# A change to a kernel

A Trainium2 kernel in raw Bass. Each change is traced through the code before it is run; then its result is given, and at the end why.

## The inputs

From the reference program:

~~~python
kernel_name = 'mk_gnn_ffn_d1_gnn_r8_d37eb0'
~~~

The reference program's inputs, by name, type and shape:

~~~text
x: float32 [6250, 256]
src: int32 [100000]
dst: int32 [100000]
L0_gnn_W1: float32 [512, 256]
L0_gnn_g1: float32 [512]
L0_gnn_b1: float32 [512]
L0_gnn_W2: float32 [256, 512]
L0_gnn_g2: float32 [256]
L0_gnn_b2: float32 [256]
L0_ffn_W1: float32 [256, 1024]
L0_ffn_b1: float32 [1024]
L0_ffn_Wg: float32 [1024, 8]
L0_ffn_bg: float32 [8]
L0_ffn_Wd: float32 [8, 1024, 256]
L0_ffn_bd: float32 [8, 256]
~~~

## The kernel

This version passes the check below. Parts that the changes do not touch are left out, as marked.

~~~python
from contextlib import ExitStack
import concourse.bass as bass
from concourse import mybir
F32, F16, I32, F32R = mybir.dt.float32, mybir.dt.float16, mybir.dt.int32, mybir.dt.float32r
I16, U8 = mybir.dt.int16, mybir.dt.uint8
ACT = mybir.ActivationFunctionType
ALU = mybir.AluOpType
AX = mybir.AxisListType
P = 128
N, C, IC, HID, NEXP, NE = 6250, 256, 512, 1024, 8, 100000
EPS = 1e-5
NT = -(-N // P)
NP_ = NT * P
LAST = N - (NT - 1) * P
KC, KI, KH = C // P, IC // P, HID // P
# ... lines 16 to 19 left out
PACK = 3
BASEONE, SHIFT = float(1 << 15), 8
ROUND = float(3 << 22)
ROLES = 3
SPAN = ((0, 2 * NT), (NT, 4 * NT), (3 * NT, 5 * NT))
# ... lines 25 to 30 left out
DENSE = (29, 30)
LAG = (3, 1)
NADJ = max(DENSE)
NG = NT - DENSE[0]
NBUILT = NT - NADJ
# ... lines 36 to 42 left out
PARTS = (6, 6, 5)
PT = len(PARTS)
BT = max(PARTS)
GR = 6
GOR = 4
# ... lines 48 to 50 left out
ROW = 8
PHASES = P // ROW
EW = 800
EPAD = EW * P
PHASE_ROWS = EPAD // P + 1
# ... lines 56 to 59 left out
T1SCALE = 2048.0
# ... lines 61 to 68 left out
def gnn_ffn_kernel(nc, x, src, dst, w1t, g1, b1, w2t, g2, b2, fw1, fb1, fwg, fbg, fwd, fbd, out, upto=99):
    with ExitStack() as ctx:
# ... lines 71 to 85 left out
        def at(name, off, shape, dt):
            return nc.alloc_sbuf_tensor_at(name, shape, dt, offset=base + off)
        R1, R2, R3, R4, R5 = 0, 52224, 102400, 152576, 177664
        END = 229368 - base
        m.at = at
        m.r1, m.r2, m.r3, m.r4, m.r5 = R1, R2, R3, R4, R5
        m.x = at("x_sb", R2, [P, NT, C], F32)
        m.table1 = at("table1", R1, [P, NT, 2 * C], F16)
# ... lines 94 to 100 stand in the diff
        m.oh_x = at("oh_x", R3 + 54016, [P, XT, P], F16)
        m.wd_at, m.rows_at = R1, R1 + 4 * NEXP * KH * C
        m.ff_at = m.rows_at + 50976
# ... lines 104 to 106 left out
        m.w1 = at("fw1_parts", m.ff_at, [P, W1ITEMS, 2, 512], F16)
        m.end = END
        take = Place(m, R5)
# ... lines 110 to 112 left out
        m.tile_tab = m.at("tile_tab", take.next, [P, 2, 64], I32)
        m.gsrc = small("gsrc", [NG, TPG], I32)
        m.gloc = small("gloc", [NG, TPG], F32)
        m.id32 = small("id32", [P], F32)
# ... lines 117 to 121 left out
        m.disP, m.rstd = m.roots[:, 0, :], m.roots[:, 1, :]
# ... lines 123 to 146 left out
        assert spare.next <= R5
# ... lines 148 to 150 left out
        m.stats2 = m.at("stats2", R5 + take.next - R5 - KI * NSB * 24, [P, KC, NT, 6], F32)
        m.work = take.next
        m.ps = ctx.enter_context(nc.psum_tensor("ps", [P, 8, 512], F32))
        m.src_pad = nc.dram_tensor("src_pad", [EPAD], I32, kind="Internal").ap()
        m.dst_pad = nc.dram_tensor("dst_pad", [EPAD], I32, kind="Internal").ap()
        m.edge_rows = nc.dram_tensor("edge_rows", [NROWS, P], I32, kind="Internal").ap()
        m.xn_dram = nc.dram_tensor("xn_dram", [NP_, 2 * C], F16, kind="Internal").ap()
# ... lines 158 to 164 stand in the diff
        args = Names()
        args.x, args.src, args.dst, args.out = x, src, dst, out
        args.w1t, args.g1, args.b1, args.w2t, args.g2, args.b2 = w1t, g1, b1, w2t, g2, b2
        args.fw1, args.fb1, args.fwg, args.fbg, args.fwd, args.fbd = fw1, fb1, fwg, fbg, fwd, fbd
        m.agg = aggregate_tensors(m)
        m.w1_raw, m.s_w1raw = at("w1_raw", R3, [P, KC, IC], F32), m.middle_sem("d_raw")
# ... lines 171 to 187 left out
        self.m, self.next = m, start
# ... lines 189 to 196 left out
def back_slot(i):
    return -i % 3
# ... lines 199 to 201 left out
    for _ in range(3):
        link(dve.tensor_tensor(t, y, y, ALU.mult))
        link(dve.scalar_tensor_tensor(t, t, -0.5, v, ALU.mult, ALU.mult))
        last = dve.scalar_tensor_tensor(y, t, 1.5, y, ALU.add, ALU.mult)
# ... lines 206 to 210 left out
def prepare(nc, m, a):
    SEG, SIGNS = 200, 8
    NS = EW // SEG
# ... lines 214 to 220 left out
    at = lambda name, off, shape, dt: m.at(name, off, shape, dt)
# ... lines 222 to 231 left out
    take = Place(m, m.r3 + 37632)
# ... lines 233 to 237 left out
    take = Place(m, m.r1 + 31232)
# ... lines 239 to 243 left out
    take = Place(m, m.work)
# ... lines 245 to 250 left out
    sel, firstm = take("sel", [P, WJ], F32), take("firstm", [P, NADJ + 1, 2], F32)
# ... lines 252 to 259 left out
    nth, lidx, gcol = take("nth", [P, NR], F32), take("lidx", [P, NR], I32), take("gcol", [P, NR], F32)
    squares, tmp = take("squares", [P, 2, NT], F32), take("rs_tmp", [P, 2, NT], F32)
# ... lines 262 to 268 stand in the diff
    s_edges, s_lrow = m.sem("a_edges"), m.sem("a_lrow")
    s_xa, s_xb, s_xtail, s_shift, s_xn, s_par = (S("a_" + n) for n in ("xa", "xb", "xtail", "shift", "xn", "par"))
    s_first, s_firstm, s_deg, s_wa, s_bs, s_rowi = (S("a_" + n) for n in ("first", "firstm", "deg", "wa", "bs", "rowi"))
    s_bc, s_col, s_idx, s_lidx, s_lsp, s_lT, s_gl = (S("a_" + n) for n in ("bc", "col", "idx", "lidx", "lsp", "lT", "gl"))
    s_over, s_overs, s_gcol, s_levels = S("a_over"), S("a_overs"), S("a_gcol"), S("a_levels")
    s_scale, s_hi, s_lo, s_out, s_gsrc = S("a_scale"), S("a_hi"), S("a_lo"), S("a_out"), S("a_gsrc")
# ... lines 275 to 289 left out
    def sync(sp):
        rows = lambda of, p0, p1: of[p0 * EW:p1 * EW].rearrange("(p n) -> p n", n=EW)
        before = lambda p0, p1: bass.AP(a.dst.tensor, p0 * EW - SEG, [[EW, p1 - p0], [1, SEG]])
# ... lines 293 to 310 left out
        to = bass.AP(m.edge_rows.tensor, P, [[EW, P], [PHASE_ROWS * P - ROW, PHASES], [1, EW]])
        sp.dma_start(to, words[:, :].unsqueeze(1).to_broadcast([P, PHASES, EW])).then_inc(s_rows, 16)
        scales[0](sp)
        sp.dma_start(m.dst_pad.rearrange("(p n) -> p n", n=EW), dst_e[:, SEG:]).then_inc(s_kept, 16)
        sp.dma_start(m.src_pad.rearrange("(p n) -> p n", n=EW), src_i[:, :]).then_inc(s_kept, 16)
        scales[6](nc, sp)
# ... lines 317 to 322 stand in the diff
        sp.wait_ge(s_par, 64)
        sp.wait_ge(s_kept, 32)
    def scalar(act):
        act.wait_ge(s_nodeh, 1)
        n = 0
        for t0, t1 in SEARCH:
            for t in range(t0, t1):
# ... lines 330 to 332 left out
                act.activation(signs[:, n % SIGNS, :], m.ps[:, NEAR[n % 4], 0:SEG], ACT.Sign, bias=nodeh[:, t:t + 1], scale=-1.0,
# ... lines 334 to 336 left out
        act.activation(m.bstart[:, :], m.ps[:, 6, 0:NT + 1], ACT.Copy).then_inc(s_bs, 1)
        def normalise(g):
            t0, t1 = STORES[g]
            for i in range(t0 + BY_DVE, t1):
                last = act.activation(m.x[:, i, :], m.x[:, i, :], ACT.Identity, bias=shift[:, i:i + 1], scale=gain[:, i:i + 1])
            last.then_inc(s_xn, 1)
        act.wait_ge(s_shift, 1)
        normalise(0)
        act.wait_ge(s_kept, 32)
        act.wait_ge(s_rows, 16)
# ... lines 347 to 352 stand in the diff
                act.activation(planes[b // 2][:, j0:j1, :], m.ps[:, KBANK[b], 0:(j1 - j0) * WP].rearrange("e (k p) -> e k p", p=WP), ACT.Copy).then_inc(s_keys, 1)
            if g == WEIGHTS:
# ... lines 355 to 359 left out
            act.wait_ge(s_xd, g + 1)
            act.wait_ge(s_xn, g + 1)
            act.activation(m.table1[:, t0:t1, :C], m.x[:, t0:t1, :], ACT.Copy).then_inc(s_hi, 1)
# ... lines 363 to 365 left out
        act.activation(m.gloc[:, :, :].rearrange("p g j -> p (g j)"), m.ps[:, 5, 0:NL], ACT.Copy).then_inc(s_gl, 1)
    def gpsimd(pool):
# ... lines 368 to 389 left out
        pool.iota(w5[:, :], [[WIN, WJ]], base=NBUILT * P + WIN // 2, channel_multiplier=HALF, allow_small_or_imprecise_dtypes=True).then_inc(s_const, 1)
# ... lines 391 to 411 left out
        for j in range(WJ):
            pool.indirect_dma_start(edges[:, j, :], None, m.edge_rows,
                                    bass.IndirectOffsetOnAxis(ap=wrow[:, j:j + 1], axis=0)).then_inc(s_edges, 16)
# ... lines 415 to 418 left out
        for c in range(NR):
            pool.indirect_dma_start(lrow[:, c, :], None, m.edge_rows,
                                    bass.IndirectOffsetOnAxis(ap=lidx[:, c:c + 1], axis=0)).then_inc(s_lrow, 16)
        pool.wait_ge(s_gsrc, 1)
        pool.wait_ge(s_out, 16 * len(STORES))
    def tensor(pe):
# ... lines 425 to 469 left out
            last = pe.matmul(m.ps[:, 7, 8 + 2 * c:10 + 2 * c], pick[:, c * P:(c + 1) * P], col[:, :], start=True, stop=True)
        last.then_inc(s_idx, 1)
# ... lines 472 to 477 stand in the diff
        for b in range(2 * PACK):
            j0, j1 = KPART[b % 2]
            if b >= 2:
                pe.wait_ge(s_lowf, b // 2)
            for j in range(j0, j1):
                ins = pe.transpose(m.ps[:, KBANK[b], (j - j0) * WP:(j - j0 + 1) * WP], (keyw, chunkf, lowf)[b // 2][:, j, :], m.id32[:WP, :WP])
# ... lines 484 to 489 stand in the diff
                for c in range(NR):
                    pe.transpose(m.ps[:, 4, c * P:(c + 1) * P], lsrc[:, c, :], m.id32[:, :])
                    last = pe.transpose(m.ps[:, 5, c * P:(c + 1) * P], lloc[:, c, :], m.id32[:, :])
                last.then_inc(s_lT, 1)
            build_group(pe, m, n)
    def vector(dve):
# ... lines 496 to 500 left out
        dve.memset(m.agg.oh_r[96:P, :, :, :], 1.0)
# ... lines 502 to 538 left out
        wide = lambda k, n: head_f[:, k, :].unsqueeze(2).to_broadcast([P, NS, n])
        dve.tensor_tensor(oh_l[:, :, :], wide(0, P), m.iota_r[:, :].unsqueeze(1).to_broadcast([P, NS, P]), ALU.is_equal).then_inc(s_oh, 1)
        high = m.iota_k[:, 0:NT].unsqueeze(1).to_broadcast([P, NS, NT])
        dve.tensor_tensor(oh_h[:, :, :], wide(1, NT), high, ALU.is_equal).then_inc(s_oh, 1)
        dve.tensor_tensor(below[:, :, :], wide(1, NT), high, ALU.is_lt).then_inc(s_oh, 1)
# ... lines 544 to 570 left out
        for s in range(2):
            half = slice(HALF * s, HALF * (s + 1))
            dve.tensor_copy(firstm[half, :, s], first[half, NBUILT:]).then_inc(s_firstm, 1)
# ... lines 574 to 602 left out
        dve.sem_inc(s_shift, 1)
# ... lines 604 to 620 left out
        dve.tensor_scalar(m.levels[0:1, 0:1], m.ps[:1, 2, 100:101], 1.0, 1.0, ALU.min, ALU.add).then_inc(s_levels, 1)
        by_half = lambda t: t[:, :, :].rearrange("e j (k h) -> e j k h", h=2)
        dve.wait_ge(s_edges, 16 * WJ)
        dve.tensor_tensor(keyw[:, :, :], halves_of(edges[:, :, :])[:, :, :, 1], w5[:, :].unsqueeze(2).to_broadcast([WP, WJ, P]), ALU.subtract).then_inc(s_keyw, 1)
# ... lines 625 to 628 left out
        for i in range(len(STORES) + 1):
            if i < len(STORES):
                for t in range(STORES[i][0], STORES[i][0] + BY_DVE):
                    last = dve.tensor_scalar(m.x[:, t, :], m.x[:, t, :], gain[:, t:t + 1], shift[:, t:t + 1], ALU.mult, ALU.add)
                last.then_inc(s_xd, 1)
# ... lines 634 to 655 left out
            if i in HOTS:
                dve.wait_ge(s_keys, 2 * PACK)
# ... lines 658 to 665 left out
        for piece in range(NPIECE):
# ... lines 667 to 672 left out
def store_table(sp, m, table, t0, t1, s_out):
    sp.dma_start(m.table_dram[t0 * P:t1 * P, :].rearrange("(t p) c -> p t c", p=P), table[:, t0:t1, :]).then_inc(s_out, 16)
class Plan:
    def __init__(self, second):
        self.nd = DENSE[second]
        self.ng = NT - self.nd
        self.dense = range(self.ng, NT)
        self.nbat = self.ng * PT
        self.blk0, self.gb0 = second * DENSE[0], second * NG
# ... lines 682 to 686 left out
    def finished(self, i):
        return [n // PT for n in self.batches(i) if n % PT == PT - 1]
def built_order():
    order, at, extra = [], [], list(range(NBUILT, NG))
# ... lines 691 to 696 left out
ORDER, PLACE = built_order()
def groups_of(step):
    if step < 0:
        return range(0)
    return range(min(GPB + AHEAD * step, GPB * NADJ), min(GPB + AHEAD * (step + 1), GPB * NADJ))
# ... lines 702 to 707 stand in the diff
assert all(not len(groups_of(i)) or groups_of(i).start >= GPB * (PLACE[i] + 1) for i in range(DENSE[0]))
assert all(groups_of(i).stop <= GPB * (PLACE[i] + 3) for i in range(DENSE[0]))
def window(w):
    half, j = divmod(w, WJ)
    return half, j, min(WIN, P - WIN * w)
def at_spot(groups, g):
    return [groups[SPOTS.index(g)]] if g in SPOTS and SPOTS.index(g) < len(groups) else []
# ... lines 715 to 721 stand in the diff
    a.idl = take("x_idl", [P, P], F16)
    a.src, a.dst = take("x_src", [P, XT], I32), take("x_dst", [P, XT], I32)
    a.loc, a.base = take("x_loc", [P, XT], F32), take("x_base", [P, 1], F32)
    a.dis, a.item = take("x_dis", [P, 1], F32), take("x_item", [P, 1], F32)
    a.blk, a.prev, a.own = take("x_blk", [P, 1], F32), take("x_prev", [P, 1], F32), take("x_own", [P, 1], F32)
    a.at, a.at_i, a.blk_i = take("x_at", [P, 1], F32), take("x_at_i", [1, 1], I32), take("x_blk_i", [1, 1], I32)
    a.cnt, a.cnt_i, a.end = take("x_cnt", [P, NT], F32), take("x_cnt_i", [P, NT], I32), take("x_end", [P, 2, NT], F32)
    a.first, a.sel, a.pick = take("x_first", [P, NT], F32), take("x_sel", [P, NT], F32), take("x_pick", [P, NT], F32)
    a.tmp = m.tmp_d
    assert take.next <= m.r5 + PACK * WJ * WP * 4
    take = Place(m, x_at)
    a.raw, a.parts, a.xshift = take("cv_raw", [P, RAWR, 512], F32), m.at("cv_parts", m.r5, [P, PARTR, 1024], F16), a.pick
    a.s_raw, a.s_put = [m.sem(f"cv_raw{q}") for q in range(RAWR)], [m.sem(f"cv_put{q}") for q in range(PARTR)]
    a.s_xs, a.s_cvhi, a.s_cvlo, a.s_zero = m.sem("cv_xs"), m.sem("cv_hi"), m.sem("cv_lo"), m.sem("cv_zero")
    a.s_abs, a.s_tail = m.sem("cv_abs"), m.sem("cv_tail")
# ... lines 737 to 743 stand in the diff
    a.s_goh, a.s_gused = S("agg_goh"), S("agg_gused")
    a.s_ghi, a.s_gev, a.s_gtp, a.s_gout = S("agg_ghi"), S("agg_gev"), S("agg_gtp"), S("agg_gout")
# ... lines 746 to 749 left out
def convert(m, a, args):
    parts = lambda n: a.parts[:, (n - NABS) % PARTR, :]
    raw = lambda n: a.raw[:, n % RAWR, :]
    def kind(n):
# ... lines 754 to 761 left out
    def load(sp, n):
# ... lines 763 to 768 left out
        if what == "abs":
            k, q = divmod(i, NEXP // 2)
            from_, to = args.fwd[2 * q:2 * q + 2, k * P:(k + 1) * P, :].rearrange("e p c -> p e c"), raw(n).rearrange("p (e c) -> p e c", c=C)
        elif what == "x":
            if i < XITEMS - 1:
                from_, to = args.x[2 * i * P:2 * (i + 1) * P, :].rearrange("(t p) c -> p t c", p=P), raw(n).rearrange("p (t c) -> p t c", c=C)
            else:
                sp.wait_ge(a.s_zero, 2)
                from_, to = args.x[(NT - 1) * P:N, :], raw(n)[:LAST, 0:C]
        elif what == "w1":
            k, half = divmod(i, 2)
            from_, to = args.fw1[k * P:(k + 1) * P, half * 512:(half + 1) * 512], raw(n)
        else:
            e, k = divmod(i, KH // 2)
            from_, to = args.fwd[e, 2 * k * P:2 * (k + 1) * P, :].rearrange("(t p) c -> p t c", p=P), raw(n).rearrange("p (t c) -> p t c", c=C)
        sp.dma_start(to, from_).then_inc(a.s_raw[n % RAWR], 16)
    def store(sp, n):
# ... lines 786 to 789 left out
        if what == "x":
            k = min(2, NT - 2 * i)
            to = m.xn_dram[2 * i * P:(2 * i + k) * P, :].rearrange("(t p) c -> p t c", p=P)
            from_ = parts(n)[:, 0:512 * k].rearrange("p (t c) -> p t c", c=512)
        else:
            to, from_ = (m.w1_dram if what == "w1" else m.wd_dram)[i, :, :], parts(n)
        sp.dma_start(to, from_).then_inc(a.s_put[(n - NABS) % PARTR], 16)
    def high(act, n):
# ... lines 798 to 804 left out
        if what == "x":
# ... lines 806 to 813 left out
            act.activation(parts(n)[:, 0:512 * k].rearrange("p (t h c) -> p t h c", h=2, c=C)[:, :, 0, :],
                           raw(n)[:, 0:C * k].rearrange("p (t c) -> p t c", c=C), ACT.Copy).then_inc(a.s_cvhi, 1)
        elif what == "w1":
            if i == 0:
                act.wait_ge(m.s_powers, 1)
            act.activation(parts(n)[:, 0:512], raw(n), ACT.Copy, scale=m.w1_scale[:, 0:1]).then_inc(a.s_cvhi, 1)
        else:
            k = i % (KH // 2)
            for t in range(2):
                last = act.activation(parts(n)[:, t * C:(t + 1) * C], raw(n)[:, t * C:(t + 1) * C], ACT.Copy,
                                      scale=m.alpha[:, 2 * k + t:2 * k + t + 1])
# ... lines 825 to 855 left out
def span(w):
    c0, c1 = SPAN[w % ROLES]
    last = WIN * (w % ROLES) + window(w)[2] - 1
    return c0, min(c1, (last // PACK + 1) * NT)
def one_hots(dve, m, n):
# ... lines 861 to 865 left out
    for i in windows_of(g):
        half, j, _ = window(i)
        w, (c0, c1) = 2 * (k - NBUILT) + half, span(i)
        dve.tensor_scalar(a.oh_r[some, n % OHR, i % ROLES, :], m.iota_r[some, :], m.keyrem[some, 1, j, w:w + 1], None, ALU.is_equal)
        last = dve.tensor_scalar(a.oh_k[some, n % OHR, i % ROLES, 0:c1 - c0], m.iota_k[some, c0:c1], m.keyrem[some, 0, j, w:w + 1],
                                 m.keyrem[some, 2, j, w:w + 1], ALU.is_equal, ALU.mult)
    last.then_inc(a.s_oh, 1)
def build_group(pe, m, n):
# ... lines 874 to 877 left out
    bank, made = m.ps[:, n % 3, :], 0
    for i in windows_of(g):
        rows, keys, (c0, c1) = a.oh_r[:, n % OHR, i % ROLES, :], a.oh_k[:, n % OHR, i % ROLES, :], span(i)
        if made > c0:
            pe.matmul(bank[:, c0:made], rows, keys[:, 0:made - c0], start=False, stop=True)
        last = pe.matmul(bank[:, made:c1], rows, keys[:, made - c0:c1 - c0], start=True, stop=i == windows_of(g)[-1])
        made = c1
    last.then_inc(a.s_build, 1)
def keep_built(act, m, n):
    a = m.agg
    q, g = divmod(n, GPB)
    if g == 0 and q >= 3:
        act.wait_ge(a.s_kept[q % 3], 16 * NPIECE * (q // 3))
    act.wait_ge(a.s_build, n + 1)
# ... lines 892 to 907 stand in the diff
    if g == 0 and q > 1:
        self_loops(dve, m, q - 1, 2)
# ... lines 910 to 913 left out
def aggregate(nc, m, args, second, table, agg, dis, lead=None):
    a = m.agg
    p = Plan(second)
    nd, ng, nbat, blk0, bat0, gb0, batches, finished = p.nd, p.ng, p.nbat, p.blk0, p.bat0, p.gb0, p.batches, p.finished
# ... lines 918 to 933 left out
    def again(eng, before, each, after=None):
# ... lines 935 to 941 left out
    def stats(dve, b):
        n = P if b < NT - 1 else LAST
        for h in range(KC):
            last = dve.bn_stats(m.stats2[:, h, b, :], agg[:, h, b * P:b * P + n])
        last.then_inc(a.s_stats, 1)
    def gather_one_hots(dve, n):
        if bat0 + n >= GOR:
            dve.wait_ge(a.s_gused, bat0 + n - GOR + 1)
        g, part = divmod(n, PT)
        for j in range(PARTS[part]):
            last = dve.tensor_scalar(m.oh_g[:, n % GOR, j, :], m.iota_r[:, :],
                                     m.gloc[:, g, part * BT + j:part * BT + j + 1], None, ALU.is_equal)
# ... lines 954 to 962 stand in the diff
                                 ALU.mult, ALU.add).then_inc(a.s_gev, 1)
    def v_main(dve):
        if second:
            cv_first(dve)
        for k in range(nd + 2):
            mine = batches(k - 1)
            groups = groups_of(k - 1) if not second else ()
            for g in range(STEPS):
# ... lines 971 to 973 left out
                if not second and k == LASTLOOP and g == STEPS - 1:
# ... lines 975 to 986 left out
                if second and g == 11:
                    if 0 <= k - 3:
                        dve.wait_ge(a.s_dout, blk0 + k - 2)
                        stats(dve, p.dense[k - 3])
                    for q in finished(k - 3):
                        dve.wait_ge(a.s_gout, gb0 + q + 1)
# ... lines 993 to 995 left out
        if second:
            dve.wait_ge(a.s_dout, blk0 + nd)
            stats(dve, p.dense[nd - 1])
            for q in finished(nd - 1):
                dve.wait_ge(a.s_gout, gb0 + q + 1)
                stats(dve, q)
    def v_again(dve):
        def before():
# ... lines 1004 to 1008 left out
            dve.wait_ge(a.s_dout, blk0 + nd)
            dve.wait_ge(a.s_gout, gb0 + ng)
# ... lines 1011 to 1021 left out
            for k in range(6):
                of, to, by = a.end[:, k % 2, :], a.end[:, 1 - k % 2, :], 1 << k
                dve.tensor_copy(to[:, 0:by], of[:, 0:by]).then_inc(a.x_end, 1)
                link(dve.tensor_tensor(to[:, by:NT], of[:, by:NT], of[:, 0:NT - by], ALU.add))
                dve.wait_ge(a.x_end, 6 * second + k + 1)
# ... lines 1027 to 1067 left out
        again(dve, before, each, after if second else None)
    def gather_batch(pe, n):
        g, part = divmod(n, PT)
        acc = m.ps[:, 5 + g % 2, :]
        if part == 0:
            if gb0 + g >= 2:
                pe.wait_ge(a.s_gev, gb0 + g - 1)
            pe.matmul(acc, m.id16[:, :], table[:, g, :], start=True, stop=False)
        pe.wait_ge(a.s_gat[n % GR], landed[n % GR] + in_slot(n))
        pe.wait_ge(a.s_goh, bat0 + n + 1)
        for j in range(PARTS[part]):
# ... lines 1079 to 1106 stand in the diff
                else:
                    pe.wait_ge(a.s_loop, NPIECE * (PLACE[i] + 1))
                    adj = m.adj[:, PLACE[i] % 3, :, :]
            mine = batches(i)
            groups = groups_of(i) if not second else ()
# ... lines 1112 to 1119 stand in the diff
                if c == 30 and i in TURNS:
                    TURNS[i](pe)
                if c in (6, 22, 38) and (6, 22, 38).index(c) < len(mine):
                    gather_batch(pe, mine[(6, 22, 38).index(c)])
# ... lines 1124 to 1130 stand in the diff
                last.then_inc(a.s_dense, 1)
    def t_again(pe):
        def each(it):
# ... lines 1134 to 1138 left out
            pe.matmul(m.ps[:, 3, :], a.idl[:, :], table[:, bass.ds(b, 1), :].rearrange("p a c -> p (a c)"), start=True, stop=False)
            for j in range(XT):
                last = pe.matmul(m.ps[:, 3, :], m.oh_x[:, j, :], m.xrows[:, j, :], start=False, stop=j == XT - 1)
            last.then_inc(a.x_mm, 1)
            pe.wait_ge(a.x_tmp, it + 1)
            for h in range(KC):
# ... lines 1145 to 1154 stand in the diff
    def a_out(act, b, at, s_tp, n, s_out):
        act.wait_ge(s_tp, n)
        act.activation(agg[:, :, b * P:(b + 1) * P], m.ps[:, 7, at:at + C].rearrange("p (h d) -> p h d", h=KC),
                       ACT.Copy).then_inc(s_out, 1)
    def a_main(act):
# ... lines 1160 to 1174 stand in the diff
                if g in (8, 9, 11, 12):
                    j = (8, 9, 11, 12).index(g)
                    for n in items(k)[j:j + 1]:
                        cv_high(act, n)
    def p_main(pool):
        if second:
            for sem in m.middle:
                pool.sem_clear(sem)
        for n in range(nbat):
            g, part = divmod(n, PT)
            if bat0 + n >= GR:
                pool.wait_ge(a.s_gused, bat0 + n - GR + 1)
            for j in range(PARTS[part]):
                pool.indirect_dma_start(m.grows[:, n % GR, j, :], None, m.table_dram,
                                        bass.IndirectOffsetOnAxis(ap=m.gsrc[:, g, part * BT + j:part * BT + j + 1], axis=0)
                                        ).then_inc(a.s_gat[n % GR], 16)
    def p_again(pool):
        def each(it):
            pool.wait_ge(a.x_idx, it * 32 + 32)
            pool.sem_inc(a.x_seen, 1)
            for j in range(XT):
# ... lines 1196 to 1214 stand in the diff
                            cv_load(sp, n + RAWR)
# ... lines 1216 to 1225 stand in the diff
                    sp.wait_ge(a.s_dense, 1 + max(i for i in range(nd) if PLACE[i] % 3 == 0))
                    sp.dma_start(m.w1_raw[:, :, :], args.w1t.rearrange("(k p) f -> p k f", p=P)).then_inc(m.s_w1raw, 16)
    def s_again(sp):
        def each(it):
# ... lines 1230 to 1232 left out
            for to, pad in ((a.src, m.src_pad), (a.dst, m.dst_pad)):
                sp.dma_start(to[:, :], pad[bass.ds(at, XT * P)].rearrange("(p j) -> p j", j=XT)).then_inc(a.x_idx, 16)
        again(sp, lambda: None, each)
    with nc.Block(no_gpsimd_drain=True) as block:
        @block.vector
        def _(dve):
# ... lines 1239 to 1243 left out
        def _(pe):
# ... lines 1245 to 1249 left out
        def _(act):
# ... lines 1251 to 1254 left out
        def _(pool):
# ... lines 1256 to 1260 left out
        def _(sp):
# ... lines 1262 to 1271 left out
def linear(nc, m, a):
    take = Place(m, m.work)
# ... lines 1274 to 1280 left out
    take = Place(m, m.r4)
# ... lines 1282 to 1285 left out
    S = m.middle_sem
# ... lines 1287 to 1315 left out
    with nc.Block(no_gpsimd_drain=True) as block:
        @block.sync
        def _(sp):
            sp.dma_start(raw2[:, :, :], a.w2t.rearrange("(k p) c -> p k c", p=P)).then_inc(s_raw2, 16)
            for t0, t1 in STORES:
                sp.wait_ge(s_tlo, t1 + 4)
                store_table(sp, m, m.table2, t0, t1, s_out)
                if t1 * P >= NP_ // 2 > t0 * P:
                    for k in range(2):
                        sp.dma_start(m.adj[:, back_slot(k), :, :], m.adj_dram[k, :, :, :]).then_inc(m.agg.s_back[back_slot(k)], 16)
            sp.wait_ge(s_out, 16 * len(STORES))
        @block.gpsimd
        def _(pool):
# ... lines 1329 to 1338 left out
            def step(i, q, k, n):
# ... lines 1340 to 1344 left out
                pool.tensor_copy(four(h_hi, q), h_all[:, :, :, bass.ds(i * P, P)]).then_inc(s_hhi, 1)
            walk2(pool, step)
        @block.vector
        def _(dve):
# ... lines 1349 to 1394 left out
            def split(i, q, n):
# ... lines 1396 to 1398 left out
                dve.tensor_tensor(four(h_lo, q), h_all[:, :, :, bass.ds(i * P, P)], four(h_hi, q).bitcast(F32), ALU.subtract).then_inc(s_split, 1)
# ... lines 1400 to 1413 left out
        def _(act):
            act.sem_inc(s_h, 4)
            act.wait_ge(s_raw, 16)
            def w_high(q):
                f0, f1 = HALVES[q]
                act.activation(w_hi[:, :, f0:f1], raw[:, :, f0:f1], ACT.Copy).then_inc(s_whi, 1)
            def high(s, par):
                act.wait_ge(s_mm, 2 * s + 2)
                act.activation(u_hi[:, par, :, :], m.agg1[:, :, cols1(s)], ACT.Copy).then_inc(s_uhi, 1)
            def evacuate(s, par):
                for q in range(2):
                    act.wait_ge(s_mm, 2 * s + (q + 1 + 4))
                    act.activation(h_of[q][:, :, cols1(s)], m.ps[:, 4 * par + 2 * q:4 * par + 2 * q + 2, 0:SB], ACT.Copy).then_inc(s_h, 1)
# ... lines 1427 to 1444 left out
            def table_high(i, bank):
                act.wait_ge(s_mm2, i + (1 + 2))
                act.activation(m.table2[:, bass.ds(i, 1), :C].rearrange("p a c -> p (a c)"), m.ps[:, bank, 0:C], ACT.Copy,
                               scale=m.dis2[:, bass.ds(i, 1)]).then_inc(s_thi, 1)
# ... lines 1449 to 1461 left out
        def _(pe):
# ... lines 1463 to 1496 left out
def finish_gnn(nc, m, a):
# ... lines 1498 to 1501 left out
    take = Place(m, m.work)
# ... lines 1503 to 1507 left out
    S = m.sem
# ... lines 1509 to 1513 left out
    done = [-(-(t0 + k) // 2) for t0, k in groups]
# ... lines 1515 to 1517 left out
    def sync(sp):
# ... lines 1519 to 1528 left out
        for q in range(len(groups) - RG):
            sp.wait_ge(s_x1, done[q])
            load(q + RG)
            if q == 3:
                sp.dma_start(gw.wg_raw[:, :, :], a.fwg.rearrange("(k p) e -> p k e", p=P)).then_inc(gw.s_par, 16)
                sp.dma_start(gw.bg[:, :], bass.AP(a.fbg.tensor, 0, [[0, P], [1, NEXP]])).then_inc(gw.s_par, 16)
        sp.dma_start(m.w1[:, :, :, :].rearrange("p n h c -> p n (h c)"), m.w1_dram.rearrange("n p f -> p n f")).then_inc(gw.s_w1, 16)
        sp.wait_ge(s_h, len(pairs))
    def gpsimd(pool, beside):
# ... lines 1538 to 1540 left out
        pool.tensor_tensor(rs2[:, :], ve2[:, :], mh[:, :KC], ALU.pow).then_inc(s_rs, 1)
# ... lines 1542 to 1547 left out
    def vector(dve, beside):
# ... lines 1549 to 1553 left out
        dve.scalar_tensor_tensor(ve2[:, :], e2[:, 0:1].to_broadcast([P, KC]), EPS, mv2[:, :, 1], ALU.mult, ALU.add).then_inc(s_ve, 1)
# ... lines 1555 to 1605 left out
    def scalar(act, beside):
# ... lines 1607 to 1612 left out
        def normalise(q):
            t0, k = groups[q]
            act.wait_ge(s_shift3, q + 1)
            for i in range(t0, t0 + k):
                act.activation(m.rows[:, i, 0:C], m.rows[:, i, 0:C], ACT.Identity, bias=shift3[:, i:i + 1], scale=rs3[:, i:i + 1]).then_inc(m.s_normed, 1)
# ... lines 1618 to 1627 left out
    def tensor(pe, beside):
        for g, (t0, k) in enumerate(pairs):
# ... lines 1630 to 1635 left out
            for i in range(k):
                acc = m.ps[:, g % 4, i * C:(i + 1) * C]
# ... lines 1638 to 1651 left out
def ffn_bounds(m, a):
    raw = m.at("w1f_abs", m.r1 + 20480, [P, KC, HID], F32)
    take = Place(m, m.r1 + 28672)
    wg_abs, babs = take("wg_abs", [P, KH, NEXP], F32), take("babs", [P, KH], F32)
    S = m.short_sem
# ... lines 1657 to 1683 left out
def ffn_powers(m):
# ... lines 1685 to 1687 left out
    def turn(pe):
        pe.wait_ge(s_low, 1)
        pe.transpose(m.ps[:1, 0, 0:P], low[:, :], m.id32[:, :])
        pe.transpose(m.ps[:1, 0, P:2 * P], m.hsum[:, :], m.id32[:, :]).then_inc(s_lowT, 1)
# ... lines 1692 to 1694 left out
    def on_vector(dve, stage):
# ... lines 1696 to 1702 left out
        if stage == 0:
            dve.wait_ge(m.agg.s_abs, NABS)
# ... lines 1705 to 1742 left out
    take = Place(m, m.work + 6144)
    g.wg_raw, g.wg = take("wg_raw", [P, KH, NEXP], F32), take("wg", [P, KH, 2 * NEXP], F16)
    g.bg = take("bgB", [P, NEXP], F32)
    g.next = take.next
    g.s_w1, g.s_par = m.sem("i_w1"), m.sem("i_par")
    return g
def gate(nc, m, a, lead):
    rows = m.rows
    wg, bg = m.gw.wg, m.gw.bg
    take = Place(m, m.gw.next)
# ... lines 1753 to 1764 left out
    limit, after, mine = take("limit", [64, NEXP], F32), take("after", [64, NEXP], F32), take("mine", [64, NEXP], F32)
    before, most, table = take("before", [64, 1], F32), take("most", [64, 1], F32), take("table", [64, 2], F32)
# ... lines 1767 to 1771 left out
    take = Place(m, m.ff_at + 8192)
# ... lines 1773 to 1783 left out
    S = m.sem
# ... lines 1785 to 1800 left out
    def blank(eng, at):
        eng.dma_start(m.sorted_h[at, :].rearrange("p (b c) -> p b c", c=C),
                      prow[:, 0:C].unsqueeze(1).to_broadcast([P, HID // C, C])).then_inc(s_padded, 16)
# ... lines 1804 to 1808 left out
        bank = 7 if p == 1 else XB
# ... lines 1810 to 1826 left out
    with nc.Block(no_gpsimd_drain=True) as block:
        @block.sync
        def _(sp):
# ... lines 1830 to 1840 left out
            for n in range(3):
                sp.wait_ge(s_hscat[n], 16 * sum(tiles(i) for i in range(NQ) if buffer_of[i] == n))
# ... lines 1843 to 1845 left out
        def _(pool):
# ... lines 1847 to 1869 left out
            def high(c):
                i, h = divmod(c, KH)
                wide = tiles(i) * P
# ... lines 1873 to 1875 left out
                pool.tensor_scalar(h_hi[:, c % HRING, 0:wide], hf[:, c % HFR, 0:wide], m.beta[:, h:h + 1], None, ALU.mult).then_inc(s_phigh, 1)
# ... lines 1877 to 1900 left out
            for n in range(3):
                pool.wait_ge(s_hscat[n], 16 * sum(tiles(i) for i in range(NQ) if buffer_of[i] == n))
# ... lines 1903 to 1905 left out
        def _(pe):
            def transpose(p):
                pe.wait_ge(m.s_normed, min(2 * p + 2, NT))
                if p >= 2:
                    pe.wait_ge(s_xt, p)
                bank = 7 if p == 1 else XB
                for j in range(pair_tiles(p)):
                    for k in range(KC):
                        last = pe.transpose(m.ps[:, bank, k * 2 * P + j * P:k * 2 * P + (j + 1) * P],
                                            rows[:, 2 * p + j, k * P:(k + 1) * P], m.id32[:, :])
                last.then_inc(s_tr, 1)
            def hidden(c):
                i, h = divmod(c, KH)
                wide = tiles(i) * P
# ... lines 1920 to 1977 left out
        def _(act):
            def xt_high(p):
# ... lines 1980 to 1982 left out
                act.activation(xt_hi[pair_cols(p)], pair_bank(p), ACT.Copy).then_inc(s_xthi, 1)
            def gelu(c):
                i, h = divmod(c, KH)
                wide = tiles(i) * P
# ... lines 1987 to 1989 left out
                act.activation(hf[:, c % HFR, 0:wide], m.ps[:, c % UB, 0:wide], ACT.Gelu, bias=m.b1f[:, h:h + 1],
                               scale=m.unscale[:, 0:1]).then_inc(s_gelu, 1)
            def high(c):
                i, h = divmod(c, KH)
                wide = tiles(i) * P
# ... lines 1995 to 1999 left out
                act.activation(h_hi[:, c % HRING, 0:wide], hf[:, c % HFR, 0:wide], ACT.Copy, scale=m.beta[:, h:h + 1]).then_inc(s_ahigh, 1)
            def keep_turned(c):
# ... lines 2002 to 2005 left out
                to, from_ = turned_views(c)
                act.activation(to, from_, ACT.Copy).then_inc(s_aturn, 1)
            def power(i):
# ... lines 2009 to 2012 left out
                act.activation(powers[:, 0:n, :], now[:, 0:n, :], ACT.Tanh, scale=0.5).then_inc(s_pow, 1)
# ... lines 2014 to 2033 left out
        def _(dve):
# ... lines 2035 to 2043 left out
            def low(c):
                i, h = divmod(c, KH)
                wide = tiles(i) * P
# ... lines 2047 to 2054 left out
            def keep_turned(c):
# ... lines 2056 to 2059 left out
                to, from_ = turned_views(c)
                dve.tensor_copy(to, from_).then_inc(s_dturn, 1)
# ... lines 2062 to 2109 left out
            def tile_table(beside):
# ... lines 2111 to 2133 left out
                dve.tensor_scalar(table[:, 1:2], table[:, 1:2], float(NEXP - 1), None, ALU.min).then_inc(s_table, 1)
# ... lines 2135 to 2137 left out
                dve.tensor_scalar(spread[:, :], m.id32[every, 0:64], twice[:, 0:1], None, ALU.mult).then_inc(s_table, 1)
                beside()
                dve.wait_ge(s_tableT, 2)
                dve.tensor_scalar(m.again[:, :], m.ps[:, XB, 0:64], lane[:, 0:1], float(NP_), ALU.is_gt, ALU.mult).then_inc(m.s_again, 1)
            def bias_parts():
# ... lines 2143 to 2150 left out
                dve.tensor_tensor(m.bd_rows[:, :, :], bd_parts[:, :].bitcast(F32).unsqueeze(1).to_broadcast([64, NEXP, C]),
                                  own[:, :].unsqueeze(2).to_broadcast([64, NEXP, C]), ALU.mult).then_inc(m.s_bdp, 1)
# ... lines 2153 to 2182 left out
BODY = 8
HB = BODY // 2
def experts(nc, m, a):
    back = m.at("back", m.rows_at, [P, HB, 4, KH, 32], F32)
    assert 4 * HB * HID <= 16 * RW * 4
    take = Place(m, m.rows_at + 24 * RW * 4)
    r = take("in_rows", [P, BODY, RW], F32)
    x1t, part, outt = (take(n, [P, HB, C], F32) for n in ("x1_rows", "part_rows", "out_rows"))
    token = take("token", [P, BODY], I32)
    assert take.next <= m.ff_at
    take = Place(m, m.ff_at + 8192)
# ... lines 2194 to 2196 left out
    S = m.sem
# ... lines 2198 to 2200 left out
    s_kept = [S(f"j_kept{q}") for q in range(BODY)]
# ... lines 2202 to 2211 left out
    def sync(sp):
        for i in range(MAXT):
# ... lines 2214 to 2218 left out
            for h in range(4):
                sp.dma_start(kept[32 * h:32 * h + 32, q, :].rearrange("p (b w) -> p b w", b=4), from_[h]).then_inc(s_kept[q], 16)
    def gpsimd(pool):
# ... lines 2222 to 2224 left out
        for i in range(MAXT):
# ... lines 2226 to 2232 left out
            pool.tensor_tensor(outt[:, q % HB, :], part[:, q % HB, :], x1t[:, q % HB, :], ALU.add).then_inc(s_out, 1)
# ... lines 2234 to 2239 left out
    def tensor(pe):
# ... lines 2241 to 2244 left out
        def step(i, q, k, n):
            e = pe.value_load(m.tile_exp[0:1, bass.ds(i, 1)], min_val=0, max_val=NEXP - 1)
            w = m.wd[:, bass.ds(e, 1), :, :, :, :].rearrange("p a k h t c -> p (a k) h t c")
            acc = m.ps[:, q % HB, 0:C]
# ... lines 2249 to 2256 left out
    def scalar(act):
        act.sem_inc(s_part, HB)
        act.wait_ge(m.s_tab, 1)
        def load_row(i, q):
            at = act.value_load(m.tile_row[0:1, bass.ds(i, 1)], min_val=0, max_val=NEXP * REG)
            act.wait_ge(s_used, i + 1)
            act.dma_start(r[:, q, :], m.sorted_rows[bass.ds(at, P), :]).then_inc(s_row[q], 16)
        def high(i, q):
            act.wait_ge(s_turn, i + 1)
            act.wait_ge(s_down, i + 1)
            act.activation(h_hi[:, q % HB, :, :].rearrange("p k (b w) -> p k b w", b=4), by_chunk(back[:, q % HB, :, :, :]), ACT.Copy).then_inc(s_high, 1)
# ... lines 2268 to 2320 left out
~~~

## The check

Each version is built for the chip and then run in the instruction-level simulator with its race detector on. The run must end, and the outputs must be finite and agree with the reference within bounds. A version can fail by a data race, a semaphore race, a deadlock, NaN or inf, wrong values, a read of memory that it has not written, or a refusal by the build. The simulator fills memory that was never written with NaN and refuses most reads of bytes that still belong to an earlier tile. The race detector takes semaphore waits and drains, with what follows from them, as order. Queue order serves between TensorE's matmuls and transposes, except in the row-tile case below; on another engine it does not order a compute instruction's write after an earlier compute instruction's read, whatever the distance. It also counts as data races, when nothing orders them, two engines on one PSUM bank and 32-partition quadrant, reads included; two matmuls from different row tiles of one tiling mode into one bank and quadrant; and two Pool instructions in which different Q7 cores both read or both write the same 16 partitions, the cores being counted from each operand's start partition. A wait on an engine's compute instruction covers its earlier compute instructions. Most reads of SBUF or PSUM bytes last written under another tensor's name are refused, padding included.

## Change 1, to the kernel above

~~~diff
--- before.py
+++ after.py
@@ -94,7 +94,7 @@
         m.table2 = at("table2", R2, [P, NT, 2 * C], F16)
         m.agg1 = at("agg1", R2, [P, KC, NP_], F32)
         m.agg2 = at("agg2", R1, [P, KC, NP_], F32)
-        m.adj = at("adj", R3, [P, 3, P, NT], F16)
+        m.adj = at("adj", R3, [P, 3, NT, P], F16)
         m.grows = at("grows", R3 + 37632, [P, GR, BT, 2 * C], F16)
         m.tmp_g = at("tmp_g", R1 + 50176, [P, 2, C], F32)
         m.xrows = at("xrows", R3 + 37632, [P, XT, 2 * C], F16)
@@ -158,7 +158,8 @@
         m.w1_dram = nc.dram_tensor("w1_dram", [W1ITEMS, P, 2 * 512], F16, kind="Internal").ap()
         m.wd_dram = nc.dram_tensor("wd_dram", [WDITEMS, P, 2 * 512], F16, kind="Internal").ap()
         m.table_dram = nc.dram_tensor("table_dram", [NP_, 2 * C], F16, kind="Internal").ap()
-        m.adj_dram = nc.dram_tensor("adj_dram", [NADJ, P, P, NT], F16, kind="Internal").ap()
+        m.adj_dram = nc.dram_tensor("adj_dram", [NADJ, P, NT, P], F16, kind="Internal").ap()
+        m.dis_dram = nc.dram_tensor("dis_dram", [NP_], F32, kind="Internal").ap()
         m.sorted_rows = nc.dram_tensor("sorted_rows", [(NEXP + 1) * REG, RW], F32, kind="Internal").ap()
         m.sorted_h = nc.dram_tensor("sorted_h", [NEXP * REG + P, HID], F32, kind="Internal").ap()
         m.s_chain, m.chained = m.sem("chain"), 0
@@ -262,7 +263,8 @@
     shift, gain = take("t1_shift", [P, NT], F32), take("t1_gain", [P, NT], F32)
     assert take.next <= m.work + 8192
     S = m.short_sem
-    s_xd = S("a_xd")
+    s_xd, s_distp, s_disrow = S("a_xd"), S("a_distp"), S("a_disrow")
+    disrow = m.at("disrow", m.r1 + 50176, [NT, P], F32)
     s_pad, s_dst, s_src, s_words, s_rows, s_kept = (S("a_" + n) for n in ("pad", "dst", "src", "words", "rows", "kept"))
     s_const, s_group, s_oh, s_hist, s_histS, s_cnt = (S("a_" + n) for n in ("const", "group", "oh", "hist", "histS", "cnt"))
     s_nodeh, s_delta, s_above, s_near, s_seen = (S("a_" + n) for n in ("nodeh", "delta", "above", "near", "seen"))
@@ -317,6 +319,8 @@
         with nc.allow_non_contiguous_dma("batch norm's parameters to partitions"):
             for to, par in ((m.bn_g1, a.g1), (m.bn_b1, a.b1), (m.bn_g2, a.g2), (m.bn_b2, a.b2)):
                 sp.dma_start(to[:, :], par.rearrange("(f p) -> p f", p=P)).then_inc(s_par, 16)
+        sp.wait_ge(s_disrow, 1)
+        sp.dma_start(m.dis_dram.rearrange("(t p) -> t p", p=P), disrow[:, :]).then_inc(m.agg.s_dis, 16)
         for t0, t1 in STORES:
             sp.wait_ge(s_lo, t1 // GT)
             store_table(sp, m, m.table1, t0, t1, s_out)
@@ -347,6 +351,9 @@
         for g, (t0, t1) in enumerate(STORES):
             if g + 1 < len(STORES):
                 normalise(g + 1)
+            if g == 0:
+                act.wait_ge(s_distp, 1)
+                act.activation(disrow[:, :], m.ps[:NT, 2, P:2 * P], ACT.Copy).then_inc(s_disrow, 1)
             for b in range(0, 4) if g == TURNED else range(4, 2 * PACK) if g == RESTS else ():
                 j0, j1 = KPART[b % 2]
                 act.wait_ge(s_keyt, b + 1)
@@ -472,6 +479,8 @@
         pe.wait_ge(s_over, 2)
         pe.matmul(m.ps[:1, 2, 100:101], over[:, 0:1], m.ones[:WP, 0:1], start=True, stop=False)
         pe.matmul(m.ps[:1, 2, 100:101], over[:NG, 1:2], m.ones[:NG, 0:1], start=False, stop=True).then_inc(s_overs, 1)
+        pe.wait_ge(s_shift, 1)
+        pe.transpose(m.ps[:NT, 2, P:2 * P], m.disP[:, :], m.id32[:, :]).then_inc(s_distp, 1)
         pe.wait_ge(s_scale, 1)
         pe.wait_ge(s_gcol, 1)
         pe.wait_ge(s_keyw, 1)
@@ -484,6 +493,7 @@
             ins.then_inc(s_keyt, 1)
         pe.wait_ge(s_levels, 1)
         pe.wait_ge(s_keys, 2 * PACK)
+        pe.wait_ge(s_disrow, 1)
         for n in range(GPB):
             if n == 4:
                 pe.wait_ge(s_lsp, 1)
@@ -702,6 +712,8 @@
 PIECES = ((0, 30, 1), (30, 75, 4), (75, 105, 6), (105, P, GPB - 1))
 NPIECE = len(PIECES)
 QUARTERS = (12, 24, 36)
+CHUNKS_OF = ((0, 13), (13, 25), (25, 37), (37, NT))
+DR = 4
 assert len(QUARTERS) == NPIECE - 1
 LASTLOOP = next(k for k in range(1, DENSE[0] + 1) if groups_of(k - 1).stop == GPB * NADJ)
 assert GPB + AHEAD * DENSE[0] >= GPB * NADJ
@@ -715,7 +727,9 @@
 def aggregate_tensors(m):
     a = Names()
     take = Place(m, m.work)
-    m.oh_g, m.tmp_d = take("oh_g", [P, GOR, BT, P], F16), take("tmp_d", [P, 2, C], F32)
+    m.oh_g = take("oh_g", [P, GOR, BT, P], F16)
+    m.disb = m.at("disb", take.next, [P, DR, P], F32)
+    m.tmp_d = take("tmp_d", [P, 2, C], F32)
     x_at = take.next
     a.oh_r, a.oh_k = take("oh_r", [P, OHR, ROLES, P], F16), take("oh_k", [P, OHR, ROLES, 3 * NT], F16)
     take = Place(m, m.r5 + PARTR * 2048)
@@ -737,7 +751,7 @@
     a.powers = ffn_powers(m)
     S = m.sem
     a.s_oh, a.s_build, a.s_adj = S("agg_oh"), S("agg_build"), S("agg_adj")
-    a.s_dense, a.s_dhi, a.s_dev, a.s_dtp, a.s_dout = S("agg_dense"), S("agg_dhi"), S("agg_dev"), S("agg_dtp"), S("agg_dout")
+    a.s_dense, a.s_dout, a.s_dis, a.s_disb = S("agg_dense"), S("agg_dout"), S("agg_dis"), [S(f"agg_disb{q}") for q in range(DR)]
     a.s_gat = [S(f"agg_gat{q}") for q in range(GR)]
     a.s_kept, a.s_back = [S(f"agg_kept{q}") for q in range(3)], [S(f"agg_back{q}") for q in range(3)]
     a.s_loop, a.s_quarter = S("agg_loop"), S("agg_quarter")
@@ -892,16 +906,16 @@
     counts = m.ps[:, n % 3, 0:KEYS].bitcast(U8).rearrange("r (g c k) -> r g k c", c=NT, k=4)
     d0 = ROLES * WIN * g
     whole, rest = divmod(min(ROLES * WIN, P - d0), PACK)
-    to = lambda at, wide, k: m.adj[:, q % 3, d0 + at:d0 + at + wide * k, :].rearrange("r (g k) c -> r g k c", k=k)
-    last = act.activation(to(0, whole, PACK), counts[:, 0:whole, 0:PACK, :], ACT.Copy)
+    to = lambda at, wide, k: m.adj[:, q % 3, :, d0 + at:d0 + at + wide * k].rearrange("r c (g k) -> r c g k", k=k)
+    last = act.activation(to(0, whole, PACK), counts[:, 0:whole, 0:PACK, :].rearrange("r g k c -> r c g k"), ACT.Copy)
     if rest:
-        last = act.activation(to(PACK * whole, 1, rest), counts[:, whole:whole + 1, 0:rest, :], ACT.Copy)
+        last = act.activation(to(PACK * whole, 1, rest), counts[:, whole:whole + 1, 0:rest, :].rearrange("r g k c -> r c g k"), ACT.Copy)
     last.then_inc(a.s_adj, 1)
 def self_loops(dve, m, q, piece):
     a = m.agg
     d0, d1, last = PIECES[piece]
     dve.wait_ge(a.s_adj, GPB * q + last + 1)
-    diag = m.adj[:, q % 3, d0:d1, ORDER[q]]
+    diag = m.adj[:, q % 3, ORDER[q], d0:d1]
     dve.tensor_tensor(diag, diag, m.id16[:, d0:d1], ALU.add).then_inc(a.s_loop, 1)
 def loops_after(dve, m, n):
     q, g = divmod(n, GPB)
@@ -954,9 +968,12 @@
         last.then_inc(a.s_goh, 1)
     def v_dense_out(dve, i):
         b = p.dense[i]
-        dve.wait_ge(a.s_dhi, blk0 + i + 1)
-        dve.scalar_tensor_tensor(m.tmp_d[:, i % 2, :], m.ps[:, 3 + i % 2, 0:C], dis[:, b:b + 1], m.tmp_d[:, i % 2, :],
-                                 ALU.mult, ALU.add).then_inc(a.s_dev, 1)
+        n = blk0 + i
+        dve.wait_ge(a.s_dense, n + 1)
+        dve.wait_ge(a.s_disb[n % DR], 16 * (n // DR + 1))
+        dve.scalar_tensor_tensor(agg[:, :, b * P:(b + 1) * P], m.ps[:, 3 + i % 2, 0:C].rearrange("p (h d) -> p h d", h=KC),
+                                 1.0 if second else 1.0 / T1SCALE, m.disb[:, n % DR, :].unsqueeze(1).to_broadcast([P, KC, P]),
+                                 ALU.mult, ALU.mult).then_inc(a.s_dout, 1)
     def v_gather_out(dve, g):
         dve.wait_ge(a.s_ghi, gb0 + g + 1)
         dve.scalar_tensor_tensor(m.tmp_g[:, g % 2, :], m.ps[:, 5 + g % 2, 0:C], dis[:, g:g + 1], m.tmp_g[:, g % 2, :],
@@ -1079,28 +1096,19 @@
             last = pe.matmul(acc, m.oh_g[:, n % GOR, j, :], m.grows[:, n % GR, j, :],
                              start=False, stop=part == PT - 1 and j == PARTS[part] - 1)
         last.then_inc(a.s_gused, 1)
-    def turn_dense(pe, b):
-        pe.wait_ge(a.s_dev, blk0 + b + 1)
-        done = gb0 + sum(len(finished(i)) for i in range(b))
-        if done:
-            pe.wait_ge(a.s_gout, done)
-        if blk0 + b >= 1:
-            pe.wait_ge(a.s_dout, blk0 + b)
-        for h in range(KC):
-            last = pe.transpose(m.ps[:, 7, h * P:(h + 1) * P], m.tmp_d[:, b % 2, h * P:(h + 1) * P], m.id32[:, :])
-        last.then_inc(a.s_dtp, 1)
     def turn_gather(pe, g, i):
         pe.wait_ge(a.s_gev, gb0 + g + 1)
-        pe.wait_ge(a.s_dout, blk0 + i)
+        if gb0 + g:
+            pe.wait_ge(a.s_gout, gb0 + g)
         for h in range(KC):
             last = pe.transpose(m.ps[:, 7, C + h * P:C + (h + 1) * P], m.tmp_g[:, g % 2, h * P:(h + 1) * P], m.id32[:, :])
         last.then_inc(a.s_gtp, 1)
     def t_main(pe):
         for i in range(nd + 1):
             if i < nd:
-                acc = m.ps[:, 3 + i % 2, :]
+                acc = m.ps[:, 3 + i % 2, 0:C]
                 if blk0 + i >= 2:
-                    pe.wait_ge(a.s_dev, blk0 + i - 1)
+                    pe.wait_ge(a.s_dout, blk0 + i - 1)
                 if second:
                     pe.wait_ge(a.s_back[back_slot(i)], 16 * (NPIECE * (i // 3) + (NPIECE if i % 3 == 2 else 1)))
                     adj = m.adj[:, back_slot(i), :, :]
@@ -1112,8 +1120,6 @@
             for c in range(NT):
                 if c % 4 == 0 and c // 4 < len(groups):
                     build_group(pe, m, groups[c // 4])
-                if c == 12 and i >= 1:
-                    turn_dense(pe, i - 1)
                 if c == 20:
                     for g in finished(i - 1):
                         turn_gather(pe, g, i)
@@ -1124,7 +1130,10 @@
                 if i == 0 and lead:
                     pe.wait_ge(lead.s_lo, c // lead.tiles + 1)
                 if i < nd:
-                    last = pe.matmul(acc, adj[:, :, c], table[:, c, :], start=c == 0, stop=c == NT - 1)
+                    for h in range(KC):
+                        for part in range(2):
+                            last = pe.matmul(acc[:, h * P:(h + 1) * P], table[:, c, part * C + h * P:part * C + (h + 1) * P], adj[:, c, :],
+                                             start=c == 0 and part == 0, stop=c == NT - 1 and part == 1)
                     if second and c in QUARTERS:
                         last.then_inc(a.s_quarter, 1)
             if i < nd:
@@ -1145,10 +1154,6 @@
                 last = pe.transpose(m.ps[:, 7, h * P:(h + 1) * P], a.tmp[:, 0, h * P:(h + 1) * P], m.id32[:, :])
             last.then_inc(a.x_tp, 1)
         again(pe, lambda: None, each)
-    def a_dense_lo(act, i):
-        b = p.dense[i]
-        act.wait_ge(a.s_dense, blk0 + i + 1)
-        act.activation(m.tmp_d[:, i % 2, :], m.ps[:, 3 + i % 2, C:2 * C], ACT.Copy, scale=dis[:, b:b + 1]).then_inc(a.s_dhi, 1)
     def a_gather_lo(act, g):
         act.wait_ge(a.s_gused, bat0 + PT * (g + 1))
         act.activation(m.tmp_g[:, g % 2, :], m.ps[:, 5 + g % 2, C:2 * C], ACT.Copy, scale=dis[:, g:g + 1]).then_inc(a.s_ghi, 1)
@@ -1160,15 +1165,11 @@
         for k in range(nd + 2):
             groups = groups_of(k - 1) if not second else ()
             for g in range(STEPS):
-                if g == 0 and 0 <= k - 2 < nd:
-                    a_dense_lo(act, k - 2)
                 if g == 2:
                     for q in finished(k - 2):
                         a_gather_lo(act, q)
                 for n in at_spot(groups, g):
                     keep_built(act, m, n)
-                if g == 4 and 0 <= k - 2 < nd:
-                    a_out(act, p.dense[k - 2], 0, a.s_dtp, blk0 + k - 1, a.s_dout)
                 if g == 7:
                     for q in finished(k - 2):
                         a_out(act, q, C, a.s_gtp, gb0 + q + 1, a.s_gout)
@@ -1196,19 +1197,26 @@
                 pool.indirect_dma_start(m.xrows[:, j, :], None, m.table_dram,
                                         bass.IndirectOffsetOnAxis(ap=a.src[:, j:j + 1], axis=0)).then_inc(a.x_gat, 16)
         again(pool, lambda: None, each)
+    def load_dis(sp, i):
+        n = blk0 + i
+        if n >= DR:
+            sp.wait_ge(a.s_dout, n - DR + 1)
+        sp.dma_start(m.disb[:, n % DR, :], bass.AP(m.dis_dram.tensor, p.dense[i] * P, [[0, P], [1, P]])).then_inc(a.s_disb[n % DR], 16)
     def s_main(sp):
         if second:
             for k in range(nd + 3):
+                if k < nd:
+                    load_dis(sp, k)
                 if k == 0:
                     for n in range(RAWR):
                         cv_load(sp, n)
-                for piece, (d0, d1, _) in enumerate(PIECES):
+                for piece, (c0, c1) in enumerate(CHUNKS_OF):
                     if 2 <= k < nd:
                         if piece:
                             sp.wait_ge(a.s_quarter, (NPIECE - 1) * (k - 2) + piece)
                         elif k >= 3:
                             sp.wait_ge(a.s_dense, blk0 + k - 2)
-                        sp.dma_start(m.adj[:, back_slot(k), d0:d1, :], m.adj_dram[k, :, d0:d1, :]).then_inc(a.s_back[back_slot(k)], 16)
+                        sp.dma_start(m.adj[:, back_slot(k), c0:c1, :], m.adj_dram[k, :, c0:c1, :]).then_inc(a.s_back[back_slot(k)], 16)
                     for n in items(k - 1)[piece:piece + 1]:
                         cv_store(sp, n)
                         if n + RAWR < NITEM:
@@ -1216,10 +1224,13 @@
             for q in range(PARTR):
                 sp.wait_ge(a.s_put[q], 16 * len(range(q, NITEM - NABS, PARTR)))
         else:
+            sp.wait_ge(a.s_dis, 16)
             for q in range(NADJ):
-                for piece, (d0, d1, _) in enumerate(PIECES):
-                    sp.wait_ge(a.s_loop, NPIECE * q + piece + 1)
-                    sp.dma_start(m.adj_dram[ORDER[q] - NBUILT, :, d0:d1, :], m.adj[:, q % 3, d0:d1, :]).then_inc(a.s_kept[q % 3], 16)
+                if q < nd:
+                    load_dis(sp, q)
+                sp.wait_ge(a.s_loop, NPIECE * (q + 1))
+                for c0, c1 in CHUNKS_OF:
+                    sp.dma_start(m.adj_dram[ORDER[q] - NBUILT, :, c0:c1, :], m.adj[:, q % 3, c0:c1, :]).then_inc(a.s_kept[q % 3], 16)
             for q in range(3):
                 sp.wait_ge(a.s_kept[q], 16 * NPIECE * len(range(q, NADJ, 3)))
                 if q == 0:
~~~

### Trace

1. Inventory, in the diff's order.
- `m.adj` and `adj_dram` become source, chunk, destination. `dis_dram` [6272] F32 is new.
- prepare: new `s_distp`, `s_disrow`; `disrow` [49,128] F32 at R1+50176.
- sync: waits `s_disrow`, stores `disrow` to `dis_dram`, increments `m.agg.s_dis`.
- scalar: waits `s_distp`, copies `m.ps[:NT, 2, P:2*P]` to `disrow`.
- tensor: after the `s_overs` matmuls, waits `s_shift` and transposes `m.disP` into bank 2, columns 128:256. It waits `s_disrow` before the builds.
- `CHUNKS_OF`, `DR`; `m.disb` [P,4,128] F32; semaphore list changed.
- `keep_built` and `self_loops` are re-indexed.
- `v_dense_out` writes `agg` from banks 3/4 and increments `s_dout`. `turn_dense` and `a_dense_lo` go, and so does ACT's dense `a_out`.
- `t_main`: four 128-column matmuls per chunk into `acc[:, 0:256]`.
- `load_dis`; piece loops by chunk ranges; the first pass stores a block after all four loops.

2. Layout. The adj size is unchanged: 3*49*128*2 = 37632 bytes, ending where `grows` starts. `CHUNKS_OF` covers 0..49 in four parts, so the `NPIECE` counts hold. `QUARTERS` 12, 24, 36 are the last chunks of the first three parts, so a quarter's increment frees exactly the chunks that are reloaded. The diagonal of block `ORDER[q]` is `adj[:, q%3, ORDER[q], d0:d1]`, which suits the new order.

3. Dense operands. lhsT is `table[:, c, 128 columns]`, K = source, M = feature. rhs is `adj[:, c, :]`, N = destination. The output is feature by destination, which `agg[:, h, b*P:...]` wants. Both operands are F16 and the output is fp32 in one bank, so they are legal. `v_dense_out` has one PSUM tensor input and one SBUF tensor input, also legal.

4. Does removing `a_dense_lo` free ACT to overwrite an adj slot still being read? `keep_built(n)` waits `a.s_build, n + 1`. Build n is issued in PE iteration i, after dense i-1, and matmuls complete in program order. The assertion `groups_of(i).stop <= GPB * (PLACE[i] + 3)` keeps that iteration off the slot of dense i. That pair is ordered.

5. First-pass `load_dis`. Trips q=0..3 wait for nothing beyond `s_dis`. Trip 4 waits `s_dout` >= 1. Block i's load sits behind the store of q=i-1, whose loops do not need dense i. Trip 28 is the last, waiting `s_dout` >= 25. No cycle appears. `disb` slot reuse is covered by `s_dout`, since DVE is the reader. The semaphore of each slot takes one load at a time.

6. `disrow` against `tmp_g`: both start at R1+50176. ACT first writes `tmp_g` in `a_gather_lo`. The DMA that reads `disrow` is waited for only by sp, through `s_dis`. Whether ACT inherits that wait before its first `tmp_g` write depends on `SPOTS` and `batches`, which are left out. This stays open and the verdict does not rest on it.

7. Bank 2 in prepare. What else touches it near the new transpose? PE runs:
 `pe.matmul(m.ps[:1, 2, 100:101], ...).then_inc(s_overs, 1)`
 `pe.wait_ge(s_shift, 1)`
 `pe.transpose(m.ps[:NT, 2, P:2 * P], ...)`.
DVE runs `dve.sem_inc(s_shift, 1)` at line 602 and, at the same function level on line 620, `dve.tensor_scalar(m.levels[0:1, 0:1], m.ps[:1, 2, 100:101], ...)`. The read touches partition 0 of bank 2. The transpose writes partitions 0..48 of bank 2. They share quadrant 0, and the columns differ, 100 against 128..255. The Trainium skill's PSUM page says that disjoint columns of one bank and quadrant still collide.

8. Can anything order them? For transpose after read, PE would need a DVE signal from after line 620. Before the transpose it waits `s_over` (an input of the `s_overs` matmuls, whose result line 620 reads) and `s_shift`, incremented 18 lines earlier. The wait `pe.wait_ge(s_levels, 1)` comes only before the builds. For read after transpose, DVE would need `s_distp`, on which only ACT waits, `s_disrow`, on which only sp and PE wait, `m.agg.s_dis`, on which only sp waits, or a later signal of PE, ACT or sp. Those later signals stand behind `pe.wait_ge(s_keyw, 1)`, `act.wait_ge(s_xd, g + 1)` and `sp.wait_ge(s_lo, t1 // GT)`, and `s_keyw`, `s_xd` and `s_lo` are incremented by DVE after line 620, so such a wait would be a cycle. The left-out lines 604-619 therefore cannot supply the order without hanging. The pair is unordered on every schedule.

9. ACT's new copy reads bank 2, partitions 0..48, after `s_distp`. It too has no order with DVE's read of partition 0 at line 620, so this is a second conflict. Against PE's later builds in bank 2, `pe.wait_ge(s_disrow, 1)` closes it.

10. Accumulation flags at c=0. The order is h=0 part 0 (start), h=0 part 1, h=1 part 0 (start), h=1 part 1. The PSUM page gives the zero region as the whole 2 KiB bank over the written quadrants. The start of h=1 therefore clears the bits of columns 0..127. At c=1, h=0 part 0 has start=False, finds the bits clear and overwrites. Chunk 0's contribution to features 0..127 is lost in all 29 dense blocks of pass one and all 30 of pass two. `build_group` survives its second start because it later adds only into columns written since that start (98..195, then 147..195). The dense loop has no such order. On the chip the result is finite wrong values.

11. Weighing. Two faults stand on printed lines. The bank-2 conflict between PE's transpose (and ACT's copy) and DVE's `levels` read occurs in prepare, and the race detector counts it whatever the timing. The lost chunk 0 comes only in the dense blocks, after prepare. The race should be met first, with the dense fault behind it. The `disrow`/`tmp_g` overlap is a lesser possibility of the same kind. The forecast is a data race on PSUM bank 2.

Verdict before the run: it fails with a data race (chance of passing: 4 in 100).

### Result

The version failed with a data race.

~~~text
PsumBankConflict: PSUM bank conflict (core 0): DVE READ(ps) and the earlier PE WRITE(ps) both use PSUM bank 2, partitions 0-31, and nothing orders them: the earlier instruction is PE instruction #430 and engine DVE is only synchronized with PE instructions through #429.
Prior Instruction I-3859 :  PE Matmult wait:S[a_shift]>=1 out=[dt.float32@ps_set+1152:[[4096, 49], [1, 128]]] in=[dt.float32@id32_65_set:[[128, 128], [1, 128]], dt.float32@roots_70_set:[[98, 128], [1, 49]]] start_tensor_calc=True stop_tensor_calc=True is_transpose=True tile_size=(128, 64) tile_position=(0, 0)  update:S[a_distp]++1
Current Instruction I-489 : DVE TensorScalarPtr wait:S[a_overs]>=1 out=[dt.int32@levels_74_set:[[1, 1], [1, 1]]] in=[dt.float32@ps_set+1124:[[4096, 1], [1, 1]], 1, 1] op0=AluOpType.min reverse0=False op1=AluOpType.add reverse1=False apply_transpose=False is_tensor_scalar_addr=False is_scalar_tensor_tensor=False is_tensor_tensor_scan=False negate_second_output=False  update:S[a_levels]++1
~~~

## Why change 1 failed

Another version passed the same check. Against the failing version:

~~~diff
--- before.py
+++ after.py
@@ -480,6 +480,7 @@
         pe.matmul(m.ps[:1, 2, 100:101], over[:, 0:1], m.ones[:WP, 0:1], start=True, stop=False)
         pe.matmul(m.ps[:1, 2, 100:101], over[:NG, 1:2], m.ones[:NG, 0:1], start=False, stop=True).then_inc(s_overs, 1)
         pe.wait_ge(s_shift, 1)
+        pe.wait_ge(s_levels, 1)
         pe.transpose(m.ps[:NT, 2, P:2 * P], m.disP[:, :], m.id32[:, :]).then_inc(s_distp, 1)
         pe.wait_ge(s_scale, 1)
         pe.wait_ge(s_gcol, 1)
@@ -1133,7 +1134,7 @@
                     for h in range(KC):
                         for part in range(2):
                             last = pe.matmul(acc[:, h * P:(h + 1) * P], table[:, c, part * C + h * P:part * C + (h + 1) * P], adj[:, c, :],
-                                             start=c == 0 and part == 0, stop=c == NT - 1 and part == 1)
+                                             start=c == 0 and h == 0 and part == 0, stop=c == NT - 1 and h == KC - 1 and part == 1)
                     if second and c in QUARTERS:
                         last.then_inc(a.s_quarter, 1)
             if i < nd:
~~~

The cause is the new `pe.transpose(m.ps[:NT, 2, P:2 * P], ...)` in prepare. It writes partitions 0..48 of PSUM bank 2. DVE's `dve.tensor_scalar(m.levels[0:1, 0:1], m.ps[:1, 2, 100:101], ...)` reads partition 0 of the same bank. PE signals `s_overs` on the matmul just before the transpose (#429), so DVE's wait `a_overs >= 1` does not cover #430. PE's own wait, `s_shift`, is raised by DVE before that read. `pe.wait_ge(s_levels, 1)` stands only ahead of the builds. In the earlier kernel the read was protected: only waits stood between the `s_overs` matmuls and `pe.wait_ge(s_keyw, 1)`, and DVE raises `s_keyw` after the read.

The check and the PSUM page state the rule: two engines on one bank and 32-partition quadrant need an order, and disjoint columns do not help.

The repair's added `pe.wait_ge(s_levels, 1)` before the transpose is a real cure. `s_levels` is incremented by the read itself and depends on nothing after the transpose. It also orders ACT's copy to `disrow`, through `s_distp`.

A chip would be exposed too. By that page an actual overlap raises `PSUM_COLLISION`, and the colliding read may return wrong data, here for `levels`. How often the two would overlap was not run.

The trace in hindsight. Steps 7 and 8 decided it; the message names that pair. Step 9's ACT pair is likely but unnamed.

Step 7's "at line 602" and "line 620" are false: the statements are 603 and 621, and step 8's "lines 604-619" should be 604 to 620; steps 8 and 9 repeat the wrong 620. Step 2's "a quarter's increment frees exactly the chunks that are reloaded" is false: load k goes into the slot of dense block k-3, which the `s_dense` wait of piece 0 has already freed whole, while the `s_quarter` waits count chunks of block k-2, in another slot, and only pace the loads. Step 5's "Trips q=0..3 wait for nothing beyond `s_dis`" is false: trips 1, 2 and 3 come after waits for `s_loop` of 4, 8 and 12.

Step 10 holds by the PSUM page. The passing version does not have that fault, since only `h == 0` starts; the failing version's values were not run. Step 6 rested on left-out lines; the passing version keeps the overlap, so the detector found it ordered there.

To carry over. When a PE write is added to a PSUM bank in use, find every other engine's access in that bank and quadrant, whatever the columns, and check that semaphore waits or drains, with what follows from them, order it and the write: for example, that a signal raised by that access or by a later compute instruction of its engine is waited for before the write, or that the access waits for the write. When a group is split over column ranges of one bank, check that no matmul with start=True comes between two matmuls that must add into the same columns; starting only on the first and stopping only on the last, as the passing version does, is the simple way.
